# A change to a kernel

A Trainium2 kernel in raw Bass. Each change is traced through the code before it is run; then its result is given, and at the end why.

## The inputs

From the reference program:

~~~python
kernel_name = 'mk_gnn_preln_d4_gnn_r32_c6fd5d'
~~~

The reference program's inputs, by name, type and shape:

~~~text
x: float32 [3125, 64]
src: int32 [103125]
dst: int32 [103125]
edge_attr_64: float32 [103125, 64]
edge_attr_64_n2: float32 [103125, 64]
edge_type_8: int32 [103125]
edge_weight: float32 [103125]
L0_gnn_W_self: float32 [2, 64, 64]
L0_gnn_W_neigh: float32 [2, 64, 64]
L0_gnn_b_neigh: float32 [2, 64]
L1_gnn_a_mu0: float32 [64]
L1_gnn_a_ls0: float32 [64]
L1_gnn_a_mu1: float32 [64]
L1_gnn_a_ls1: float32 [64]
L1_gnn_W0: float32 [64, 64]
L1_gnn_b0: float32 [64]
L1_gnn_W1: float32 [64, 64]
L1_gnn_b1: float32 [64]
L2_gnn_W1l: float32 [64, 320]
L2_gnn_b1l: float32 [320]
L2_gnn_W1r: float32 [64, 320]
L2_gnn_b1r: float32 [320]
L2_gnn_att1: float32 [5, 64]
L2_gnn_bias1: float32 [64]
L2_gnn_W2l: float32 [64, 320]
L2_gnn_b2l: float32 [320]
L2_gnn_W2r: float32 [64, 320]
L2_gnn_b2r: float32 [320]
L2_gnn_att2: float32 [5, 64]
L2_gnn_bias2: float32 [64]
L2_gnn_Wfc: float32 [64, 64]
L2_gnn_bfc: float32 [64]
L3_gnn_W1: float32 [8, 64, 64]
L3_gnn_Q1: float32 [8, 64, 4]
L3_gnn_K1: float32 [8, 64, 4]
L3_gnn_b1: float32 [64]
L3_gnn_W2: float32 [8, 64, 64]
L3_gnn_Q2: float32 [8, 64, 4]
L3_gnn_K2: float32 [8, 64, 4]
L3_gnn_b2: float32 [64]
~~~

## The kernel

This version passes the check below. Parts that the changes do not touch are left out, as marked.

~~~python
import concourse.bass as bass
from concourse import mybir
from concourse.alu_op_type import AluOpType as ALU
from contextlib import ExitStack
F32 = mybir.dt.float32
BF16 = mybir.dt.bfloat16
I32 = mybir.dt.int32
ACT = mybir.ActivationFunctionType
AX = mybir.AxisListType.X
P = 128
N = 3125
E = 103125
D = 64
# ... lines 14 to 30 left out
BANK = 512
R = 8
HA = 5
HR = 4
DR = D // HR
# ... lines 36 to 41 left out
def build(nc, io, out):
    ctx = ExitStack()
    with ctx:
        phase = [0]
        def sb(name, shape, dt=F32, stack=ctx, side=None):
            return stack.enter_context(nc.sbuf_tensor(f"{name}_{phase[0]}", shape, dt, side=side))
        def pb(name, shape, dt=F32, stack=ctx):
            return stack.enter_context(nc.psum_tensor(f"{name}_{phase[0]}", shape, dt))
        def sem(name):
            return ctx.enter_context(nc.semaphore(name))
        meta = io["edge_fields"]
        chunk_row_dram = nc.dram_tensor("chunk_rows", [3, NS], I32, kind="Internal").ap()
        low_rows = nc.dram_tensor("low_rows", [NG, HALF, C], F32, kind="Internal").ap()
        types_dram = nc.dram_tensor("types", [P, 3, NS], I32, kind="Internal").ap()
        node_table = nc.dram_tensor("node_table", [N, D], F32, kind="Internal").ap()
        xl_rows = nc.dram_tensor("xl_rows", [BN, NB, HA * D + HA], F32, kind="Internal").ap()
        xl_table = nc.dram_tensor("xl_table", [N, HA * D + HA], F32, kind="Internal").ap()
        rel_table = nc.dram_tensor("rel_table", [N * R, D + HR], F32, kind="Internal").ap()
        turned_dram = nc.dram_tensor("onehots_turned", [NG, BN, HALF * P], BF16, kind="Internal").ap()
        onehots_dram = nc.dram_tensor("onehots_kept", [NG, P, HALF * BN], F32, kind="Internal").ap()
        stash_a = nc.dram_tensor("stash_a", [NG, P, HALF * (HA * D + HA)], F32, kind="Internal").ap()
        stash_r = nc.dram_tensor("stash_r", [NG, P, HALF * (D + HR)], F32, kind="Internal").ap()
        X = sb("X", [BN, NB, D])
        H = sb("H", [BN, NB, D])
        ident = sb("ident", [P, P])
        ident_b = sb("ident_b", [P, P], BF16)
        pos = sb("pos", [P, P])
        part = sb("part", [P, 1])
        dloc = sb("dloc", [P, NS])
        rows = sb("rows", [1, 2, NS], I32)
        bc_n = sb("bc_n", [BN, 9, D])
# ... lines 73 to 80 stand in the diff
        early = ExitStack()
        key = sb("key", [P, NT, C], F32, early)
        e_ls = sb("e_ls", [P, 4, D], F32, early)
        w0 = sb("w0", [P, 2, D], F32, early)
        w1 = sb("w1", [D, 2, D], F32, early)
        w3t = sb("w3t", [D, 2, R, D], F32, early)
        kq = sb("kq", [D, 2, R, 2, HR], F32, early)
        weight_all = sb("weight_all", [P, NS], F32, early)
        low_all = sb("low_all", [P, NS], F32, early)
        high_all = sb("high_all", [P, NS], F32, early)
        fifth_all = sb("fifth_all", [P, NS], F32, early)
        dve_step = sem("dve_step")
        steps = [0]
        def link(ins):
            steps[0] += 1
            ins.then_inc(dve_step, 1)
            nc.vector.wait_ge(dve_step, steps[0])
        s_const = sem("constants_made")
        s_dst = sem("dst_loaded")
        s_cnt = sem("counts_made")
        s_sum = sem("counts_summed")
        s_idx = sem("row_indices_made")
        s_rowsT = sem("chunk_rows_turned")
# ... lines 104 to 112 left out
        s_x = sem("weights_loaded")
# ... lines 114 to 130 left out
        def norm(act, dve, part_of, st_tiles, scale=None):
# ... lines 132 to 148 left out
            for g in range(NB // NW):
                some = slice(NW * g, NW * (g + 1))
                v.scalar_tensor_tensor(H[:, some, :], cen[:, some, :], 0.0, var[:, some].unsqueeze(2).to_broadcast([BN, NW, D]),
                                       ALU.max, ALU.mult).then_inc(rows_ready.sem, 1)
        def write_rows(sp):
            for g in range(NB // NW):
                sp.wait_ge(rows_ready.sem, rows_ready.at(g + 1))
                sp.dma_start(node_table.rearrange("(b p) f -> p b f", p=BN)[:, NW * g:NW * (g + 1), :],
                             H[:, NW * g:NW * (g + 1), :]).then_inc(nodes_written.sem, 16)
            sp.wait_ge(nodes_written.sem, nodes_written.at(16 * (NB // NW)))
        st = ExitStack()
        with st:
# ... lines 161 to 197 left out
            def slot_of(slot):
                field = {SRC: 0, TYPE: 2, WEIGHT: 3}
                return fields[:, field[slot], :, :] if slot in field else fin[:, slot, :, :]
            ps_cnt = pb("ps_cnt", [P, BANK], F32, st)
            ps_row = pb("ps_row", [P, BANK], F32, st)
            ps_turn = pb("ps_turn", [P, 2, 2 * BANK], F32, st)
            with nc.Block() as block:
                @block.sync
                def _(sp):
                    sp.dma_start(dst_l[:, :], io["dst"].rearrange("(p k) -> p k", p=EP)).then_inc(s_dst, 16)
                    sp.dma_start(X[:, :, :], io["x"].rearrange("(b p) f -> p b f", p=BN)).then_inc(s_rows, 16)
                    for n, name in enumerate(("L0_gnn_b_neigh", "L1_gnn_b0", "L1_gnn_b1", "L2_gnn_bias1", "L2_gnn_bias2", "L2_gnn_bfc", "L3_gnn_b1", "L3_gnn_b2")):
                        for k in range(2 if n == 0 else 1):
                            v = io[name][k] if n == 0 else io[name]
                            sp.dma_start(bc_n[:, n + (k if n == 0 else 1), :], v.partition_broadcast(BN)).then_inc(s_x, 16)
                    for n, name in enumerate(("L1_gnn_a_mu0", "L1_gnn_a_ls0", "L1_gnn_a_mu1", "L1_gnn_a_ls1")):
                        sp.dma_start(e_ls[:, n, :], io[name].partition_broadcast(P)).then_inc(s_x, 16)
                    for n, name in enumerate(("L2_gnn_b1l", "L2_gnn_b1r", "L2_gnn_b2l", "L2_gnn_b2r")):
                        sp.dma_start(w2[D:D + 1, n, :], io[name].rearrange("(o f) -> o f", o=1)).then_inc(s_x, 16)
                    for n, name in enumerate(("L2_gnn_W1l", "L2_gnn_W1r", "L2_gnn_W2l", "L2_gnn_W2r")):
                        sp.dma_start(w2[0:D, n, :], io[name]).then_inc(s_x, 16)
                    for n in range(2):
                        sp.dma_start(att_bc[:, n, :], io[f"L2_gnn_att{n + 1}"].rearrange("h f -> (h f)").partition_broadcast(P)).then_inc(s_x, 16)
# ... lines 221 to 227 stand in the diff
                    sp.dma_start(wfc[:, :], io["L2_gnn_Wfc"]).then_inc(s_x, 16)
                    sp.wait_ge(s_rowsC, 1)
                    for k in range(3):
                        sp.dma_start(chunk_row_dram[k, :].rearrange("(t c) -> t c", t=NT),
                                     rows7[:, k, :]).then_inc(s_rowsD, 16)
                    sp.wait_ge(s_rowsD, 48)
                    sp.dma_start(rows[0:1, :, :], chunk_row_dram[0:2, :].rearrange("k n -> (k n)").rearrange("(a k n) -> a k n", a=1, k=2)).then_inc(s_rowsS, 16)
                    sp.wait_ge(s_rowsS, 16)
                    write_rows(sp)
                    sp.wait_ge(s_x, 16 * 38)
                    sp.wait_ge(s_over, 1)
                    sp.dma_start(low_rows.rearrange("g q c -> (g q) c").rearrange("(t p) c -> p t c", p=P),
                                 over[:, :, :]).then_inc(s_lowD, 16)
                    sp.wait_ge(s_slotC, NREC + 1)
                    sp.dma_start(types_dram[:, 0:2, :], kept).then_inc(s_slotD, 16)
                    sp.dma_start(types_dram[:, 2, :], fifth_all[:, :].bitcast(I32)).then_inc(s_slotD, 16)
                    sp.wait_ge(s_slotD, 32)
                    sp.wait_ge(s_lowD, 16)
                @block.gpsimd
                def _(pool):
                    nc.gpsimd.iota(pos[:, :], [[1, P]], base=0, channel_multiplier=0,
                                   allow_small_or_imprecise_dtypes=True).then_inc(s_const, 1)
                    nc.gpsimd.iota(part[:, :], [[1, 1]], base=0, channel_multiplier=1,
                                   allow_small_or_imprecise_dtypes=True).then_inc(s_const, 1)
                    nc.gpsimd.iota(cid[:, :], [[P, NT]], base=0, channel_multiplier=1,
                                   allow_small_or_imprecise_dtypes=True).then_inc(s_const, 1)
                    nc.gpsimd.memset(ones[:, :], 1.0).then_inc(s_const, 1)
                    pool.wait_ge(s_idx, 1)
                    for t in range(NT):
                        pool.indirect_dma_start(got[:, t, :, :].rearrange("p c a -> p (c a)"), None, meta,
                                                bass.IndirectOffsetOnAxis(e0i[:, t:t + 1], 0)).then_inc(s_got, 16)
                @block.tensor
                def _(pe):
                    pe.wait_ge(s_const, 4)
                    pe.wait_ge(s_cnt, 1)
                    nc.tensor.matmul(ps_cnt[:, 0:NB + 1], ones[0:EP, :], cnt[:, :], start=True, stop=True).then_inc(s_sum, 1)
                    pe.wait_ge(s_idx, 2)
                    for k in range(3):
                        last = nc.tensor.transpose(ps_row[0:NT, k * P:(k + 1) * P], be[:, k, :], ident[:, :])
                    last.then_inc(s_rowsT, 1)
                    for a, slot in enumerate(ORDER):
                        pe.wait_ge(s_slotA, a + 1)
                        if a >= 2:
                            pe.wait_ge(s_slotC, a - 1)
                        for t in range(NT):
                            last = nc.tensor.transpose(ps_turn[:, a % 2, t * P:(t + 1) * P], slot_of(slot)[:, t, :], ident[:, :])
                        last.then_inc(s_slotT, 1)
                @block.scalar
                def _(act):
                    act.wait_ge(s_rowsT, 1)
                    nc.scalar.activation(rows7[:, :, :], ps_row[0:NT, 0:3 * P].rearrange("t (k c) -> t k c", k=3),
                                         ACT.Copy).then_inc(s_rowsC, 1)
                    norm(act, None, "scalar", norm_tiles)
                    for a, slot in enumerate(ORDER):
                        act.wait_ge(s_slotT, a + 1)
                        dest = (src_all[:, :], kept[:, 0, :], dloc[:, :], weight_all[:, :], low_all[:, :], high_all[:, :],
                                kept[:, 1, :].bitcast(F32), fifth_all[:, :])[slot]
                        nc.scalar.activation(dest, ps_turn[:, a % 2, 0:NS], ACT.Copy).then_inc(s_slotC, 1)
                    act.wait_ge(s_x, 16 * 38)
                    for k in (1, 3):
                        last = nc.scalar.activation(e_ls[:, k, :], e_ls[:, k, :], ACT.Exp)
                    last.then_inc(s_slotC, 1)
# ... lines 290 to 295 stand in the diff
                    dve.wait_ge(s_dst, 16)
                    v.memset(cnt[:, 0:1], 0.0)
                    v.memset(cnt[:, NB:NB + 1], float(E // EP))
                    link(v.tensor_copy(dst_f[:, :], dst_l[:, :]))
                    for b in range(1, NB):
                        link(v.tensor_scalar(cmp_l[:, :], dst_f[:, :], float(BN * b), None, ALU.is_lt, ALU.add,
                                             accum_out=cnt[:, b:b + 1]))
                    v.tensor_copy(t_f[:, 0:1], part[:, 0:1]).then_inc(s_cnt, 1)
                    dve.wait_ge(s_sum, 1)
                    link(v.tensor_copy(first[:, :], ps_cnt[:, 0:NB + 1]))
                    link(v.tensor_tensor(nb[:, :], first[:, 1:NB + 1], first[:, 0:NB], ALU.subtract))
                    link(v.tensor_scalar(t_i[:, :], nb[:, :], float(C - 1), None, ALU.add))
                    link(v.tensor_scalar(t_j[:, :], t_i[:, :], 7, None, ALU.arith_shift_right))
                    link(v.tensor_scalar(nch[:, :], t_j[:, :], 1.0, None, ALU.max))
                    link(v.tensor_tensor_scan(cs[:, :], ones[:, 0:NB], nch[:, :], 0.0, ALU.mult, ALU.add))
                    link(v.tensor_tensor(cs[:, :], cs[:, :], nch[:, :], ALU.subtract))
                    link(v.scalar_tensor_tensor(pad[:, :], cs[:, :], float(C), first[:, 0:NB], ALU.mult, ALU.subtract))
                    v.memset(dpad[:, 0:1], 0.0)
                    link(v.tensor_tensor(dpad[:, 1:NB], pad[:, 1:NB], pad[:, 0:NB - 1], ALU.subtract))
                    link(v.tensor_tensor(cmp[:, :, :], cid[:, :].unsqueeze(2).to_broadcast([P, NT, NB]),
                                         cs[:, :].unsqueeze(1).to_broadcast([P, NT, NB]), ALU.is_ge))
                    link(v.tensor_reduce(be[:, 0, :], cmp[:, :, :], AX, ALU.add))
                    link(v.tensor_scalar(be[:, 0, :], be[:, 0, :], -1.0, None, ALU.add))
# ... lines 319 to 342 left out
                    v.scalar_tensor_tensor(fin[:, SRC_TYPE, :, :], a_src, float(R), fields[:, 2, :, :], ALU.mult, ALU.add).then_inc(s_slotA, 1)
# ... lines 344 to 446 left out
        def keep_index(act, IDX, index, i, k):
            nc.scalar.activation(IDX[:, k, :], index[:, bass.ds(i * U + HALF * k, HALF)], ACT.Copy).then_inc(index_kept.sem, 1)
# ... lines 449 to 483 left out
        def dense(cat, k, pieces, take, before=None, after=None, sp_program=None, between=None, act_between=None, also=None, slices=None):
            phase[0] += 1
            es = ExitStack()
            with es:
# ... lines 488 to 490 left out
                with nc.Block() as block:
# ... lines 492 to 535 left out
                    def _(act):
                        for b in range(NB):
# ... lines 538 to 540 left out
                            nc.scalar.activation(catT[0:k, b % 2, 0:BN], ps_t[0:k, b % 2, 0:BN], ACT.Copy).then_inc(copied_b.sem, 1)
# ... lines 542 to 563 left out
        def split_table(HP, rest):
            v = nc.vector
            by_feature = H[:, :, :].rearrange("p (b a) f -> p a f b", a=FIVE)
# ... lines 567 to 576 left out
        def load_low_row(sp, LR, i, k, fetch=FETCH):
# ... lines 578 to 626 left out
        def weighted_sums(CAT, inv_deg, has, hist):
            phase[0] += 1
            es = ExitStack()
            with es:
# ... lines 631 to 656 left out
                with nc.Block() as block:
# ... lines 658 to 672 left out
                    def _(act):
                        for k in range(K):
                            keep_index(act, IDX, src_all, 0, k)
                        with act.Fori(0, TURNS) as i:
                            for k in range(K):
# ... lines 678 to 682 left out
                                else:
                                    act.wait_ge(onehots_in[k].sem, onehots_in[k].at(16 * i + 16))
                                    nc.scalar.activation(SN[:, group_of(k), :], S[:, group_of(k), :], ACT.Copy).then_inc(narrow_made.sem, 1)
                                    act.wait_ge(turned.sem, turned.at(n + 1))
                                    act.wait_ge(stashed[k].sem, stashed[k].at(16 * i))
                                    nc.scalar.activation(ST[0:BN, group_of(k), :], ps_T[0:BN, :, :], ACT.Copy).then_inc(turned_copied.sem, 1)
# ... lines 689 to 691 left out
                                nc.scalar.activation(W[:, k, :], weight_all[:, bass.ds(i * U + HALF * k, HALF)], ACT.Copy).then_inc(weights_kept.sem, 1)
# ... lines 693 to 695 left out
                                for q in range(HALF):
                                    last = nc.scalar.activation(M[:, HALF * k + q, 0:D], G[:, HALF * k + q, :], ACT.Copy,
# ... lines 698 to 701 left out
                    def _(dve):
# ... lines 703 to 728 left out
                        link(v.tensor_copy(CAT[:, :, 0:D], H[:, :, :]))
# ... lines 730 to 917 left out
        with ls:
# ... lines 919 to 921 left out
            for l in range(2):
                weighted_sums(CAT, inv_deg, has, l == 0)
                def take(dve, b, ps, l=l):
                    return nc.vector.tensor_tensor(H[:, b, :], ps[:, 0, 0:D], bc_n[:, l, :], ALU.add)
                def between(dve, b):
                    ready_rows(dve, b, lambda some: nc.vector.tensor_scalar(H[:, some, :], H[:, some, :], 0.0, None, ALU.max))
                def after(dve):
                    link(nc.vector.tensor_tensor(X[:, :, :], X[:, :, :], H[:, :, :], ALU.add))
                if l == 0:
                    dense(CAT[:, :, :], 2 * D, [w0[:, l, :]], take, None, None, write_rows, between)
                    rows_over()
                else:
                    dense(CAT[:, :, :], 2 * D, [w0[:, l, :]], take, None, after)
        ls = ExitStack()
        with ls:
# ... lines 937 to 941 left out
            for l in range(2):
                attribute_sums(AGG, io["edge_attr_64" if l == 0 else "edge_attr_64_n2"], e_ls[:, 2 * l, :], e_ls[:, 2 * l + 1, :], norm_of[:, 1, :])
                exps = sem(f"softmax_exps_{l}")
                def take(dve, b, ps, l=l):
                    return nc.vector.tensor_tensor(H[:, b, :], ps[:, 0, 0:D], bc_n[:, 2 + l, :], ALU.add)
                def between(dve, b):
                    ready_rows(dve, b, lambda some: nc.vector.scalar_tensor_tensor(
                        H[:, some, :], H[:, some, :], 0.0, norm_of[:, 0, some].unsqueeze(2).to_broadcast([BN, NW, D]), ALU.max, ALU.mult))
                def after(dve):
                    v = nc.vector
                    link(v.tensor_reduce(red[:, :], H[:, :, :], AX, ALU.max))
                    link(v.tensor_tensor(H[:, :, :], H[:, :, :], bcd(red[:, :]), ALU.subtract))
                if l == 0:
                    dense(AGG[:, :, :], D, [w1[:, l, :]], take, None, None, write_rows, between)
                    rows_over()
                else:
                    dense(AGG[:, :, :], D, [w1[:, l, :]], take, None, after)
            with nc.Block() as block:
                @block.scalar
                def _(act):
                    nc.scalar.activation(H[:, :, :], H[:, :, :], ACT.Exp).then_inc(exps, 1)
                @block.vector
                def _(dve):
                    v = nc.vector
                    dve.wait_ge(exps, 1)
                    link(v.tensor_reduce(red[:, :], H[:, :, :], AX, ALU.add))
                    link(v.reciprocal(red[:, :], red[:, :]))
                    link(v.tensor_tensor(H[:, :, :], H[:, :, :], bcd(red[:, :]), ALU.mult))
                    link(v.tensor_tensor(X[:, :, :], X[:, :, :], H[:, :, :], ALU.add))
# ... lines 971 to 974 left out
        def segments_phase():
            phase[0] += 1
            es = ExitStack()
            with es:
# ... lines 979 to 986 left out
                ps_w = pb("ps_w", [P, BANK], F32, es)
                ends_made, ends_turned, links_made, links_turned, masks_made, masks_stored, products = (once(x) for x in (
                    "ends_made", "ends_turned", "links_made", "links_turned", "masks_made", "masks_stored", "weight_products"))
                with nc.Block() as block:
                    @block.vector
                    def _(dve):
                        v = nc.vector
                        link(v.tensor_copy(ends[:, 0, :, :], key[:, :, 0].unsqueeze(2).to_broadcast([P, NT, HA])))
                        v.tensor_copy(ends[:, 1, :, :], key[:, :, C - 1].unsqueeze(2).to_broadcast([P, NT, HA])).then_inc(ends_made, 1)
                        v.memset(masks[:, CONT, :, 0:1], 0.0)
                        link(v.tensor_tensor(masks[:, CONT, :, 1:C], key[:, :, 1:C], key[:, :, 0:C - 1], ALU.is_equal))
                        link(v.tensor_scalar(masks[:, PEN_L, :, :], masks[:, CONT, :, :], -1.0, -FAR, ALU.add, ALU.mult))
                        v.memset(masks[:, PEN_R, :, C - 1:C], FAR)
                        link(v.tensor_copy(masks[:, PEN_R, :, 0:C - 1], masks[:, PEN_L, :, 1:C]))
                        link(v.tensor_scalar(masks[:, LAST, :, 0:C - 1], masks[:, CONT, :, 1:C], -1.0, 1.0, ALU.mult, ALU.add))
                        dve.wait_ge(ends_turned, 1)
                        link(v.tensor_copy(ends_r[:, :, :], ps_r[0:HA, :, 0:NS]))
                        link(v.tensor_tensor(single[:, :], ends_r[:, 0, :], ends_r[:, 1, :], ALU.is_equal))
                        v.memset(row_m[:, LINK_C, 0:1], 0.0)
                        v.memset(link_n[:, NS - 1:NS], 0.0)
                        link(v.tensor_tensor(row_m[:, LINK_C, 1:NS], ends_r[:, 0, 1:NS], ends_r[:, 1, 0:NS - 1], ALU.is_equal))
                        link(v.tensor_copy(link_n[:, 0:NS - 1], row_m[:, LINK_C, 1:NS]))
                        link(v.tensor_tensor(row_m[:, ROW_C, :], row_m[:, LINK_C, :], single[:, :], ALU.mult))
                        link(v.tensor_scalar(row_m[:, ROW_L, :], row_m[:, ROW_C, :], -1.0, -FAR, ALU.add, ALU.mult))
                        link(v.tensor_scalar(row_m[:, LINK_L, :], row_m[:, LINK_C, :], -1.0, -FAR, ALU.add, ALU.mult))
                        link(v.tensor_scalar(row_m[:, LINK_R, :], link_n[:, :], -1.0, -FAR, ALU.add, ALU.mult))
                        link(v.tensor_tensor(single[:, :], single[:, :], link_n[:, :], ALU.mult))
                        link(v.tensor_scalar(row_m[:, ROW_R, :], single[:, :], -1.0, -FAR, ALU.add, ALU.mult))
                        dve.sem_inc(links_made, 1)
                        dve.wait_ge(links_turned, 1)
                        link(v.tensor_scalar(masks[:, LAST, :, C - 1], ps_c[:, 0:NT * HA].rearrange("p (t h) -> p t h", h=HA)[:, :, 0],
# ... lines 1018 to 1024 stand in the diff
                        for k in range(2):
                            for t in range(NT):
                                last = nc.tensor.transpose(ps_r[0:HA, k, t * P:(t + 1) * P], ends[:, k, t, :], ident[:, :])
                        last.then_inc(ends_turned, 1)
                        for l in range(2):
                            for k in range(2):
                                for r in range(R):
                                    n = ((l * 2 + k) * R + r) * HR
                                    last = nc.tensor.matmul(ps_w[0:D, n:n + HR], w3t[:, l, r, :], kq[:, l, r, k, :], start=True, stop=True)
                        last.then_inc(products, 1)
                        pe.wait_ge(links_made, 1)
                        for t in range(NT):
                            last = nc.tensor.transpose(ps_c[:, t * HA:(t + 1) * HA], link_n[:, t * P:(t + 1) * P], ident[0:HA, 0:HA])
                        last.then_inc(links_turned, 1)
                    @block.sync
                    def _(sp):
                        sp.wait_ge(masks_made, 1)
                        sp.dma_start(masks_dram, masks[:, :, :, :].rearrange("p m t c -> p (m t c)")).then_inc(masks_stored, 16)
                        sp.dma_start(row_masks_dram, row_m[:, :, :].rearrange("p m c -> p (m c)")).then_inc(masks_stored, 16)
            return masks_stored
        sm_masks_in = Counted("masks_loaded")
        sm_turned_in = Counted("scores_turned")
# ... lines 1047 to 1061 left out
        def softmax_phase(SCORE, heads, leaky, with_self, masks):
            phase[0] += 1
            es = ExitStack()
            with es:
# ... lines 1066 to 1081 left out
                with nc.Block() as block:
# ... lines 1083 to 1115 left out
                    def _(act):
                        for n, (tile, h) in enumerate(fields):
                            act.wait_ge(sm_turned_in.sem, sm_turned_in.at(n + 1))
                            nc.scalar.activation(tile[:, h, :], ps_t[:, n % 2, 0:NS], ACT.Copy).then_inc(sm_copied_in.sem, 1)
# ... lines 1120 to 1127 left out
                        for n, (place, _, _) in enumerate(leaving):
                            act.wait_ge(sm_turned_out.sem, sm_turned_out.at(n + 1))
                            nc.scalar.activation(SCORE[:, :, place], ps_t[:, n % 2, 0:NS], ACT.Copy).then_inc(sm_copied_out.sem, 1)
# ... lines 1131 to 1230 left out
        rows_kept = Counted("turned_rows_kept", 1)
# ... lines 1232 to 1243 left out
        def pair_scores(SCORE, XR, l, masks):
# ... lines 1245 to 1253 left out
            with es:
# ... lines 1255 to 1263 left out
                with nc.Block() as block:
# ... lines 1265 to 1308 left out
                    def _(act):
                        for k in range(K):
                            keep_index(act, IDX, src_all, 0, k)
                        def widen(i, m):
# ... lines 1313 to 1316 left out
                            nc.scalar.activation(SW[0:BN, j % WIDE:j % WIDE + 2, :], ST[0:BN, j:j + 2, :], ACT.Copy).then_inc(widened.sem, 1)
                        def turn(i, last_turn):
                            for m in range(PT):
                                act.wait_ge(dest_made.sem, dest_made.at(PT * i + m + 1))
                                nc.scalar.activation(SCORE[:, bass.ds(i * U + 2 * m, 2), HA:2 * HA], ps_Z[:, m % 2, :, GW:PW],
                                                     ACT.Copy).then_inc(self_kept.sem, 1)
# ... lines 1323 to 1377 left out
                    c.over(NCH // 2)
                index_kept.over(GROUPS + K)
                for c in (mult_made, reduced, scored):
                    c.over(NCH // QD)
        def relation_scores(SCORE, XQ, src_type, types, fifths, l, masks):
            phase[0] += 1
            FR = D + HR
            ONE = 1
            LAST_J = HALF - ONE
            es = ExitStack()
            with es:
                IDX = sb("index", [P, K, HALF], I32, es)
                G = sb("gathered_rows", [P, U, FR], F32, es)
                ST = sb("onehots_turned", [P, U, P], BF16, es)
                T1 = sb("onehots_type", [P, K, HALF, 3 * R], F32, es)
                PQ = sb("picked", [P, K, HALF, 3 * R, HR], F32, es)
                thrice = sb("types_thrice", [P, 3 * R], F32, es)
                RED = sb("query_scores", [P, K, HALF, HR], F32, es)
                LR = sb("low_rows", [P, K, P], F32, es)
                OT = sb("low_onehots", [P, K, ONE, FIVE, P], BF16, es)
                HI = sb("fifth_onehots", [P, K, ONE, FIVE], F32, es)
                HP = sb("table_parts", [BN, 3, FIVE, D, FIVE], BF16, es)
# ... lines 1400 to 1406 stand in the diff
                ps_Q = pb("ps_Q", [P, 2, BANK], F32, es)
                ps_G = pb("ps_G", [P, 2, BANK], F32, es)
                ps_W = pb("ps_W", [P, 2 * BANK], F32, es)
                ps_X = pb("ps_X", [P, BANK], F32, es)
                ids = pb("ps_ids", [P, BANK], F32, es)
                by_type = w3[:, l, :, :].rearrange("i r f -> i f r")
                keys_by_type = wkq[:, l, 0, :, :].rearrange("i r h -> i h r")
                with nc.Block() as block:
                    @block.sync
                    def _(sp):
                        def turn(i, last_turn):
                            for k in range(K):
                                chunks_free(sp, i, k)
                                load_turned(sp, ST, i, k)
                                if not last_turn:
                                    load_low_row(sp, LR, i + 1, k, ONE)
                        for k in range(K):
                            load_low_row(sp, LR, 0, k, ONE)
                        load_masks(sp, masks)
                        with sp.Fori(0, TURNS - 1) as i:
                            turn(i, False)
                        turn(TURNS - 1, True)
                        for c in stashed:
# ... lines 1430 to 1434 left out
                    def _(pe):
                        def turn_rows(i, k):
# ... lines 1437 to 1440 left out
                            pe.wait_ge(rows_kept.sem, rows_kept.at(n))
                            pe.sem_inc(pe_seen, 1)
                            nc.tensor.transpose(ps_X[0:D, 0:P], XF[:, k % 2, :], ident[:, :]).then_inc(rows_turned.sem, 1)
                        def rows_by_type(i, k):
                            i, k = i + k // K, k % K
                            n = K * i + k
                            pe.wait_ge(rows_kept.sem, rows_kept.at(n + 1))
                            pe.wait_ge(typed_picked.sem, typed_picked.at(n))
                            nc.tensor.matmul(ps_W[:, 0:D * R], XT[:, k % 2, :], by_type, start=True, stop=True)
                            nc.tensor.matmul(ps_W[:, D * R:FR * R], XT[:, k % 2, :], keys_by_type, start=True, stop=True).then_inc(typed_made.sem, 1)
# ... lines 1451 to 1461 left out
                                last.then_inc(dest_made.sem, 1)
                                if not (last_turn and k + 1 >= K):
                                    rows_by_type(i, k + 1)
                                if not (last_turn and k + 2 >= K):
                                    turn_rows(i, k + 2)
                                if not (last_turn and k + 3 >= K):
                                    fetch_rows(pe, OT, HP, ps_G, i, k + 3, ONE)
                        for c in (chunk_done, *stashed, bank_picked, row_picked, low_made, rows_kept, typed_picked):
                            nc.tensor.nop().then_inc(c.sem, c.credit)
                        pe.wait_ge(table_split.sem, table_split.at(1))
                        fetch_rows(pe, OT, HP, ps_G, 0, 0, ONE)
                        fetch_rows(pe, OT, HP, ps_G, 0, 1, ONE)
                        turn_rows(0, 0)
                        fetch_rows(pe, OT, HP, ps_G, 0, 2, ONE)
                        turn_rows(0, 1)
                        rows_by_type(0, 0)
                        with pe.Fori(0, TURNS - 1) as i:
                            turn(i, False)
                        turn(TURNS - 1, True)
                    @block.scalar
                    def _(act):
                        def keep_turned(i, k):
                            i, k = i + k // K, k % K
# ... lines 1485 to 1491 stand in the diff
                                    keep_turned(i, k + 2)
                                act.wait_ge(row_typed.sem, row_typed.at(K * i + k + 1))
                                act.wait_ge(gathered[k].sem, gathered[k].at(16 * LAST_J * (i + 1)))
                                act.sem_inc(act_seen, 1)
                                act.dma_start(stash_r[bass.ds(K * i + k, 1), :, :].rearrange("o p r -> (o p) r"),
                                              G[:, group_of(k), :].rearrange("p c f -> p (c f)")).then_inc(stashed[k].sem, 16)
                                keep_index(act, IDX, src_type, i + 1, k)
                        for c in (typed_made,):
                            act.sem_inc(c.sem, c.credit)
                        for k in range(K):
                            keep_index(act, IDX, src_type, 0, k)
                        for k in range(2):
                            keep_turned(0, k)
                        with act.Fori(0, TURNS - 1) as i:
                            turn(i, False)
                        turn(TURNS - 1, True)
                    @block.vector
                    def _(dve):
                        v = nc.vector
                        def types_at(i, k):
                            i, k = i + k // K, k % K
                            v.tensor_tensor(T1[:, k, :, :], thrice[:, :].unsqueeze(1).to_broadcast([P, HALF, 3 * R]),
                                            types[:, bass.ds(i * U + HALF * k, HALF)].unsqueeze(2).to_broadcast([P, HALF, 3 * R]), ALU.is_equal).then_inc(leaky_made.sem, 1)
                        def pick_type(i, k):
# ... lines 1516 to 1520 left out
                            v.tensor_tensor(WB[:, :, :], ps_W[:, 0:FR * R].rearrange("p (f r) -> p f r", r=R),
                                            T1[:, k, LAST_J, 0:R].unsqueeze(1).to_broadcast([P, FR, R]), ALU.mult).then_inc(typed_picked.sem, 1)
# ... lines 1523 to 1530 left out
                        def turn(i, last_turn):
                            for k in range(K):
                                n = K * i + k
                                dve.wait_ge(leaky_made.sem, leaky_made.at(n + 1))
                                dve.wait_ge(dest_made.sem, dest_made.at(n + 1))
                                v.tensor_tensor(PQ[:, k, :, :, :].rearrange("p (b c) x h -> p b (c x) h", b=2),
                                                ps_Q[:, :, 0:QH * QW].rearrange("p b (x h) -> p b x h", h=HR),
                                                T1[:, k, :, :].rearrange("p (b c) x -> p b (c x)", b=2).unsqueeze(3).to_broadcast([P, 2, QH * 3 * R, HR]),
                                                ALU.mult).then_inc(mult_made.sem, 1)
                                dve.wait_ge(mult_made.sem, mult_made.at(n + 1))
                                v.tensor_reduce(RED[:, k, :, :], PQ[:, k, :, :, :].rearrange("p c x h -> p c h x"), AX, ALU.add).then_inc(reduced.sem, 1)
                                if not (last_turn and k + 1 >= K):
                                    types_at(i, k + 1)
                                    pick_type(i, k + 1)
                                if not last_turn:
                                    make_low_onehots(dve, LR, OT, HI, ids, i, k + 4, ONE, fifths)
                                if not (last_turn and k + 3 >= K):
                                    pick_row(i, k + 3)
                                dve.wait_ge(gathered[k].sem, gathered[k].at(16 * LAST_J * (i + 1)))
                                dve.wait_ge(reduced.sem, reduced.at(n + 1))
                                dve.wait_ge(row_typed.sem, row_typed.at(n + 1))
                                v.tensor_tensor(SCORE[:, bass.ds(i * U + HALF * k, HALF), :], RED[:, k, :, :],
                                                G[:, group_of(k), D:FR], ALU.add).then_inc(chunk_done.sem, HALF)
# ... lines 1554 to 1559 stand in the diff
                        for k in range(K):
                            make_low_onehots(dve, LR, OT, HI, ids, 0, k, ONE, fifths)
                        for k in range(3):
                            pick_row(0, k)
                        types_at(0, 0)
                        pick_type(0, 0)
                        with dve.Fori(0, TURNS - 1) as i:
                            turn(i, False)
                        turn(TURNS - 1, True)
                for c in (*loaded, *stashed):
                    c.over(16 * TURNS)
                for c in gathered:
                    c.over(16 * LAST_J * TURNS)
                chunk_done.over(NCH)
                index_kept.over(GROUPS + K)
                for c in (dest_made, leaky_made, mult_made, reduced, rows_turned, rows_kept, typed_made, typed_picked, row_typed):
                    c.over(GROUPS)
                picks_over(ONE)
        def shared_sums(SUM, SCORE, heads, width, stash, with_self, last_load=None):
            phase[0] += 1
            out_w = D + heads
            HT = 4
            LT = GROUPS // HT
            arrived = loaded
            es = ExitStack()
            with es:
# ... lines 1586 to 1595 left out
                with nc.Block() as block:
# ... lines 1597 to 1656 left out
                    if with_self:
                        @block.scalar
                        def _(act):
                            with act.Fori(0, LT) as i:
                                for h in range(HT):
                                    act.wait_ge(msg_made.sem, msg_made.at(HT * i + h - 1))
                                    nc.scalar.activation(SH[:, h % 2, :, :], SCORE[:, bass.ds(HALF * (HT * i + h), HALF), DH:heads], ACT.Copy).then_inc(shares_kept.sem, 1)
                                    act.wait_ge(shares_kept.sem, shares_kept.at(HT * i + h + 1))
                                    act.wait_ge(arrived[h].sem, arrived[h].at(16 * i + 16))
                                    for q in range(HALF):
                                        for k in range(DH, heads):
                                            nc.scalar.activation(PR[:, h % 2, q, k, :], G[:, HALF * h + q, k * D:(k + 1) * D], ACT.Copy,
# ... lines 1669 to 1708 left out
        for l in range(2):
# ... lines 1710 to 1713 left out
            with ls:
# ... lines 1715 to 1717 left out
                with xs:
# ... lines 1719 to 1722 left out
                    with xt:
# ... lines 1724 to 1742 left out
                        def take_xr(act, b, ps_o):
                            for of in (b - 1, b) if b == NB - 1 else (b - 1,) if b > 0 else ():
                                act.wait_ge(multiplied_b.sem, multiplied_b.at(of + 1))
                                nc.scalar.activation(XRv[:, of, 0:GW], ps_o[0:BN, of % 2, 1, 0:GW], ACT.Copy).then_inc(xr_taken.sem, 1)
# ... lines 1747 to 1768 left out
                        dense(H[:, :, :], D, [WA[:, 0, :], WA[:, 1, :]], take, before, None, store, between, take_xr, xr_taken,
# ... lines 1770 to 1789 left out
                def own_rows(dve, g, SUM=SUM, XL=XL, lone=lone, xl_back=xl_back, l=l):
# ... lines 1791 to 1804 left out
                    link(v.tensor_scalar(H[:, some, :], heads[:, :, 0, :], 0.0, None, ALU.max))
# ... lines 1806 to 1811 left out
        with AGG_s:
            def take(dve, b, ps):
                v = nc.vector
                return v.tensor_tensor(H[:, b, :], ps[:, 0, 0:D], bc_n[:, 6, :], ALU.add)
            def after(dve):
                link(nc.vector.tensor_tensor(X[:, :, :], X[:, :, :], H[:, :, :], ALU.add))
            dense(H[:, :, :], D, [wfc[:, :]], take, None, after, load_types, slices=own_rows)
        hold.close()
        norm_phase()
        for l in range(2):
            FR = D + HR
            ls = ExitStack()
            with ls:
                phase[0] += 1
                SCORE = sb("score", [P, NS, HR], F32, ls)
                xs = ExitStack()
                with xs:
                    XQ = sb("query_parts", [BN, NB * 3 * R * HR], BF16, xs)
                    XQv = XQ[:, :].rearrange("p (b s f) -> p b s f", s=3, f=R * HR)
                    xt = ExitStack()
                    with xt:
                        T3 = sb("rel_rows", [BN, NB, R, FR], F32, xt)
                        Q3 = sb("queries", [BN, NB * R * HR], F32, xt)
                        Q3v = Q3[:, :].rearrange("p (b f) -> p b f", b=NB)
                        rel_stored = once("rel_stored")
                        def take(dve, b, ps, T3=T3, Q3v=Q3v):
                            v = nc.vector
                            v.tensor_copy(T3[:, b, :, 0:D], ps[:, 0, :].rearrange("p (r f) -> p r f", f=D))
                            v.tensor_copy(T3[:, b, :, D:FR], ps[:, 1, 0:R * HR].rearrange("p (r h) -> p r h", h=HR))
                            return v.tensor_copy(Q3v[:, b, :], ps[:, 1, R * HR:2 * R * HR])
                        def between(dve, b, XQv=XQv, Q3v=Q3v):
                            if b % NW != NW - 1:
                                return
                            v = nc.vector
                            some = slice(b + 1 - NW, b + 1)
                            dve.wait_ge(taken_b.sem, taken_b.at(b + 1))
                            for k in range(3):
                                link(v.tensor_copy(XQv[:, some, k, :], Q3v[:, some, :]))
                                if k < 2:
                                    link(v.tensor_tensor(Q3v[:, some, :], Q3v[:, some, :], XQv[:, some, k, :], ALU.subtract))
                        def store(sp, T3=T3, rel_stored=rel_stored):
                            for g in range(NB // NW):
                                sp.wait_ge(taken_b.sem, taken_b.at(NW * (g + 1)))
# ... lines 1855 to 1861 stand in the diff
                    relation_scores(SCORE, XQ, kept_types[:, 0, :], kept_types[:, 1, :].bitcast(F32), kept_types[:, 2, :].bitcast(F32), l, masks)
                softmax_phase(SCORE, HR, True, False, masks)
                kept.close()
                SUM = sb("sums", [BN, NB, D + HR], F32, ls)
                shared_sums(SUM, SCORE, HR, FR, stash_r, False)
                with nc.Block() as block:
                    @block.vector
                    def _(dve):
                        v = nc.vector
                        link(v.tensor_scalar(SUM[:, :, D:], SUM[:, :, D:], TINY, None, ALU.add))
                        link(v.reciprocal(SUM[:, :, D:], SUM[:, :, D:]))
                        link(v.tensor_tensor(H[:, :, :].rearrange("p b (h f) -> p b h f", h=HR), SUM[:, :, 0:D].rearrange("p b (h f) -> p b h f", h=HR),
                                             SUM[:, :, D:].unsqueeze(3).to_broadcast([BN, NB, HR, DR]), ALU.mult))
                        link(v.tensor_tensor(H[:, :, :], H[:, :, :], bcn(bc_n[:, 7 + l, :]), ALU.add))
                        if l == 0:
                            link(v.tensor_scalar(H[:, :, :], H[:, :, :], 0.0, None, ALU.max))
                        else:
                            link(v.tensor_tensor(X[:, :, :], X[:, :, :], H[:, :, :], ALU.add))
        s_out = sem("out_stored")
        with nc.Block() as block:
            @block.sync
            def _(sp):
                sp.dma_start(out.rearrange("(b p) f -> p b f", p=BN), X[:, :, :]).then_inc(s_out, 16)
# ... lines 1885 to 1887 left out
def kernel(**inputs):
# ... lines 1889 to 1893 left out
    arrays, io = {}, {}
    def give(name, a):
        a = _np.ascontiguousarray(a)
        arrays[f"in_{name}_dram"] = a
        io[name] = nc.dram_tensor(f"in_{name}_dram", a.shape, _mybir.dt.from_np(a.dtype), kind="ExternalInput").ap()
# ... lines 1899 to 1912 left out
    build(nc, io, out)
    r = _run(nc, [arrays], core_ids=[0])
    return r.results[0]["out_0_dram"]
~~~

## The check

Each version is built for the chip and then run in the instruction-level simulator with its race detector on. The run must end, and the outputs must be finite and agree with the reference within bounds. A version can fail by a data race, a semaphore race, a deadlock, NaN or inf, wrong values, a read of memory that it has not written, or a refusal by the build. The simulator fills memory that was never written with NaN and refuses most reads of bytes that still belong to an earlier tile.

## Change 1, to the kernel above

~~~diff
--- before.py
+++ after.py
@@ -73,8 +73,8 @@
         att_bc = sb("att_bc", [P, 2, HA * D])
         w2 = sb("w2", [D + 1, 4, HA * D])
         wfc = sb("wfc", [D, D])
-        w3 = sb("w3", [D, 2, R, D])
-        wkq = sb("wkq", [D, 2, 2, R, HR])
+        w3 = sb("w3", [P, 2, R, D])
+        wkq = sb("wkq", [P, 2, 2, R, HR])
         deg_in = sb("deg_in", [BN, NB])
         deg_out = sb("deg_out", [BN, NB])
         src_all = sb("src_all", [P, NS], I32)
@@ -221,7 +221,7 @@
                         sp.dma_start(w0[0:D, n, :], io["L0_gnn_W_self_T"][n]).then_inc(s_x, 16)
                         sp.dma_start(w0[D:P, n, :], io["L0_gnn_W_neigh_T"][n]).then_inc(s_x, 16)
                         sp.dma_start(w1[:, n, :], io[f"L1_gnn_W{n}"]).then_inc(s_x, 16)
-                        sp.dma_start(w3[:, n, :, :], io[f"L3_gnn_W{n + 1}"].rearrange("r i o -> i r o")).then_inc(s_x, 16)
+                        sp.dma_start(w3[0:D, n, :, :], io[f"L3_gnn_W{n + 1}"].rearrange("r i o -> i r o")).then_inc(s_x, 16)
                         sp.dma_start(w3t[:, n, :, :], io[f"L3_gnn_W{n + 1}_T"].rearrange("r i o -> i r o")).then_inc(s_x, 16)
                         sp.dma_start(kq[:, n, :, 0, :], io[f"L3_gnn_K{n + 1}"].rearrange("r i o -> i r o")).then_inc(s_x, 16)
                         sp.dma_start(kq[:, n, :, 1, :], io[f"L3_gnn_Q{n + 1}"].rearrange("r i o -> i r o")).then_inc(s_x, 16)
@@ -290,6 +290,8 @@
                 @block.vector
                 def _(dve):
                     v = nc.vector
+                    for w in (w3[D:P, :, :, :], wkq[D:P, :, :, :, :]):
+                        v.memset(w, 0.0)
                     dve.wait_ge(s_const, 4)
                     link(v.tensor_scalar(ident[:, :], pos[:, :], part[:, 0:1], None, ALU.is_equal))
                     link(v.tensor_copy(ident_b[:, :], ident[:, :]))
@@ -1018,7 +1020,7 @@
                                              -1.0, 1.0, ALU.mult, ALU.add))
                         dve.sem_inc(masks_made, 1)
                         dve.wait_ge(products, 1)
-                        link(v.tensor_copy(wkq[:, :, :, :, :].rearrange("p l k r h -> p (l k r h)"), ps_w[0:D, 0:4 * R * HR]))
+                        link(v.tensor_copy(wkq[0:D, :, :, :, :].rearrange("p l k r h -> p (l k r h)"), ps_w[0:D, 0:4 * R * HR]))
                     @block.tensor
                     def _(pe):
                         pe.wait_ge(ends_made, 1)
@@ -1400,7 +1402,7 @@
                 rest = sb("table_rest", [BN, FIVE, D, FIVE], F32, es)
                 BR = sb("rows_by_feature", [P, 2, D, FIVE], F32, es)
                 XF = sb("fetched_rows", [P, 2, D], F32, es)
-                XT = sb("fetched_turned", [D, 2, P], F32, es)
+                XT = sb("fetched_turned", [P, 2, P], F32, es)
                 WB = sb("rows_by_type", [P, FR, R], F32, es)
                 QH = HALF // 2
                 QW = 3 * R * HR
@@ -1485,7 +1487,7 @@
                             n = K * i + k
                             act.wait_ge(rows_turned.sem, rows_turned.at(n + 1))
                             act.wait_ge(typed_made.sem, typed_made.at(n - 1))
-                            nc.scalar.activation(XT[:, k % 2, :], ps_X[0:D, 0:P], ACT.Copy).then_inc(rows_kept.sem, 1)
+                            nc.scalar.activation(XT[0:D, k % 2, :], ps_X[0:D, 0:P], ACT.Copy).then_inc(rows_kept.sem, 1)
                         def turn(i, last_turn):
                             for k in range(K):
                                 if not (last_turn and k + 2 >= K):
@@ -1554,6 +1556,7 @@
                         for c in (rows_turned, row_typed):
                             dve.sem_inc(c.sem, c.credit)
                         link(v.memset(SCORE[:, NCH:NS, :], 0.0))
+                        link(v.memset(XT[D:P, :, :], 0.0))
                         link(v.tensor_copy(thrice[:, :].rearrange("p (s r) -> p s r", r=R), pos[:, 0:R].unsqueeze(1).to_broadcast([P, 3, R])))
                         make_ids(ids)
                         split_table(HP, rest[:, :, :, :])
@@ -1855,7 +1858,7 @@
                                 sp.dma_start(rel_table.rearrange("(b p r) w -> p b (r w)", p=BN, r=R)[:, NW * g:NW * (g + 1), :],
                                              T3[:, NW * g:NW * (g + 1), :, :].rearrange("p b r w -> p b (r w)")).then_inc(rel_stored, 16)
                             sp.wait_ge(rel_stored, 16 * (NB // NW))
-                        dense(H[:, :, :], D, [w3[:, l, :, :].rearrange("p r f -> p (r f)"), wkq[:, l, :, :, :].rearrange("p k r h -> p (k r h)")],
+                        dense(H[:, :, :], D, [w3[0:D, l, :, :].rearrange("p r f -> p (r f)"), wkq[0:D, l, :, :, :].rearrange("p k r h -> p (k r h)")],
                               take, None, None, store, between)
                     kept = ExitStack()
                     masks = sb("masks", [P, 4, NS], F32, kept, "right")
~~~

### Trace

1. The diff, hunk by hunk.
- Hunk 1: `w3` and `wkq` grow from 64 to 128 partitions; free size unchanged.
- Hunk 2: the weight DMA now writes `w3[0:D, n]`; still 16 on `s_x`.
- Hunk 3: two unlinked `v.memset` on `w3[D:P]` and `wkq[D:P]` at the head of the first vector program; no semaphore.
- Hunk 4: the copy out of `ps_w[0:D]` writes `wkq[0:D]`.
- Hunk 5: `XT` grows to `[P, 2, P]`.
- Hunk 6: the ScalarE copy writes `XT[0:D, k % 2, :]` from `ps_X[0:D, 0:P]`.
- Hunk 7: `link(v.memset(XT[D:P, :, :], 0.0))` in the vector program of `relation_scores`; one more step on `dve_step`.
- Hunk 8: `dense` receives `w3[0:D, l]` and `wkq[0:D, l]`.
- Unchanged text with new meaning: `by_type`, `keys_by_type` and `XT[:, k % 2, :]` in `rows_by_type` now span 128 partitions.

2. Space. Per partition `w3` holds 2·8·64·4 = 4096 bytes, `wkq` 2·2·8·4·4 = 512, `XT` 2·128·4 = 1024. Only the partition count changes, and a tensor on fewer partitions already reserves its bytes on all 128. No address moves and nothing grows.

3. Hunk 2. The source `rearrange("r i o -> i r o")` is [64, 8, 64], and so is `w3[0:D, n, :, :]`. The DMA count is unchanged, so `wait_ge(s_x, 16 * 38)` still stands.

4. Hunk 3, legality. Both memsets are fp32 SBUF writes starting at partition 64, 64 partitions wide, taken from dim 0: 1024 and 128 elements per partition. The passing code already slices `w2[D:D + 1]` and `w0[D:P]` for DMA, which says nothing for VectorE; the operand here covers two whole quadrants, 64 to 127, with a contiguous free pattern and an aligned start.

5. Hunk 3, concurrent accesses. Question: does the memset overlap the sync queue's DMA into `w3`? The DMA writes partitions 0 to 63 and the memset writes 64 to 127: disjoint bytes. The two memsets touch different tensors. The next VectorE instruction writes `ident` and reads `pos` and `part`, after `dve.wait_ge(s_const, 4)`; it shares no byte with them. Unlinked memsets followed by a linked instruction are the form of `v.memset(cnt[:, 0:1], 0.0)` further down. The hazard that the Trainium skill's page "VectorE: DVE Perf Modes" describes needs two SBUF tensor inputs starting in different quadrants, and a memset has no input.

6. Hunk 3, first reader. `w3[D:P]` and `wkq[D:P]` are read only through `by_type` and `keys_by_type`, in layer 3, many blocks later. After the memsets the same engine runs dozens of `link` steps, each waiting on the completion of a later VectorE instruction. The Trainium skill's page "PSUM — Partial Sum Buffer" gives VectorE a strict FIFO queue, and the VectorE page reports that one intervening instruction or a semaphore removes the stale read. From there chains such as `s_cnt` to `pe.wait_ge(s_cnt, 1)` carry the order to TensorE. Both tensors live on `ctx`, so the zeros survive. Any other reader of `w3` or `wkq` in the omitted lines cannot be seen; the printed uses are hunks 2, 4, 8 and the two views.

7. Hunk 4. Destination `wkq[0:D]` flattened is [64, 2·2·8·4 = 128]; source `ps_w[0:D, 0:4 * R * HR]` is [64, 128]. The shapes agree, and the write leaves the zeros in partitions 64 to 127 alone.

8. The matmuls in `rows_by_type`. The stationary operand `XT[:, k % 2, :]` is [128, 128]; `by_type` is [128, 64, 8], 512 columns, into `ps_W[:, 0:512]`, one bank. `keys_by_type` is [128, 4, 8], 32 columns, into `ps_W[:, 512:544]` (`FR * R` = 68·8 = 544), the second bank. Contraction 128 matches on both operands and fills the array. Output shapes and banks are as before. Rows 64 to 127 add 0·0, so the sums equal the old ones provided both sides hold zeros; a NaN on either side would spread, which makes step 10 the deciding one.

9. Hunk 6. `XT[0:D, k % 2, :]` is [64, 128], like `ps_X[0:D, 0:P]`. With n = K·i + k, trips n = 0 and 1 fill slots 0 and 1; trip n = 2 overwrites slot 0 after `typed_made.at(n - 1)`, the count reached by the matmul pair of n = 0; the last trip follows the same rule. These waits are untouched. The copy writes partitions 0 to 63 and the hunk 7 memset partitions 64 to 127, so no byte is shared.

10. Hunk 7, order against the first TensorE read. `XT` is allocated anew for each l, and the memset sits inside `relation_scores`, so both slots are zeroed for l = 0 and l = 1. Question: can `rows_by_type(0, 0)` read `XT[D:P, 0, :]` before the memset lands? The vector program runs `link(v.memset(XT[D:P, :, :], 0.0))`: increment on completion, then `nc.vector.wait_ge(dve_step, steps[0])`. Only after that wait come the `thrice` copy, `make_ids(ids)` and `split_table(HP, rest[:, :, :, :])`. TensorE executes `pe.wait_ge(table_split.sem, table_split.at(1))` before its first `fetch_rows` and before `rows_by_type(0, 0)`. The increment of `table_split` lies in omitted lines; the printed part of `split_table` opens with `v = nc.vector`, and it produces the `HP` that `fetch_rows` consumes. A second chain is printed further: `rows_by_type` waits `rows_kept.at(n + 1)`, raised by the ScalarE copy, which waits `rows_turned.at(n + 1)`, raised by the transpose of `XF`. `XF` holds rows picked after the fetch, and `pick_row(0, k)` stands in the vector program below the memset. Both routes start from VectorE work issued after the link's wait.

11. Hunk 7, the count on `dve_step`. `link` raises `steps[0]` at trace time and waits for that value. The new call stands outside `dve.Fori`, so it runs exactly once per call, and later links take the next numbers. Its neighbours write `SCORE[:, NCH:NS, :]` and `thrice`, neither overlapping `XT`. The bytes of `XT[D:P]` belonged to tensors of earlier blocks, as did those of every tensor on `es`; the write is the first access under the new name and comes at the same point as the `SCORE` memset. Later trips never write partitions 64 to 127 again.

12. Hunk 8. The pieces are [64, 512] and [64, 2·8·4 = 64], matching `catT[0:k]` with k = D. `dense` computes what it computed before.

13. Weighing. The change pads a contraction from 64 to 128 with zeros on both operands. Shapes, banks, DMA counts and space hold. The riskiest new access is the TensorE read of `XT[D:P, 0, :]` in `rows_by_type(0, 0)`; it is closed by the link on the memset, followed by `split_table`, and `pe.wait_ge(table_split.sem, table_split.at(1))`. Next in risk are the unlinked memsets of hunk 3, closed by the links that follow on VectorE. The residual doubt is an unseen use of `w3` or `wkq` at the old shape. The forecast is a pass.

Verdict before the run: it passes the check (chance of passing: 88 in 100).

### Result

The version passed the check. It also gave the right result on a Trainium2 chip.

## Why change 1 passed

A near version failed with a data race:

~~~text
RaceCondition: Serialization hazard (Pool instruction with Q7 core 4 writing SBUF partitions 64-79 then Pool instruction with Q7 core 0 writing SBUF partitions 64-79): the earlier instruction is Pool instruction #9 and engine Pool is only synchronized with Pool instructions through #4 when the current instruction issues; two Q7 cores both reading, or both writing, the same 16 SBUF partitions at the same time can corrupt data and hang the Pool engine (seen on trn2 hardware). Make the Pool engine wait for the earlier instruction's completion before it issues the current one.
Earlier instruction:
[cut]
~~~

From that version to this one:

~~~diff
--- before.py
+++ after.py
@@ -253,6 +253,4 @@
                                    allow_small_or_imprecise_dtypes=True).then_inc(s_const, 1)
                     nc.gpsimd.memset(ones[:, :], 1.0).then_inc(s_const, 1)
-                    for w in (w3[D:P, :, :, :], wkq[D:P, :, :, :, :]):
-                        nc.gpsimd.memset(w, 0.0)
                     pool.wait_ge(s_idx, 1)
                     for t in range(NT):
@@ -293,4 +291,6 @@
                 def _(dve):
                     v = nc.vector
+                    for w in (w3[D:P, :, :, :], wkq[D:P, :, :, :, :]):
+                        v.memset(w, 0.0)
                     dve.wait_ge(s_const, 4)
                     link(v.tensor_scalar(ident[:, :], pos[:, :], part[:, 0:1], None, ALU.is_equal))
~~~

The weakest place was the zeroing of `w3[D:P]` and `wkq[D:P]`: two memsets with no semaphore. The near version issued them as `nc.gpsimd.memset(w, 0.0)` straight after `nc.gpsimd.memset(ones[:, :], 1.0)`. The rule comes from the message: two Q7 cores writing the same 16 partitions at once are a hazard on trn2, whatever the bytes. Cores count from the operand's start partition. With start 0, partitions 64-79 fall to core 4; with start 64, to core 0. The message is cut before naming the pair; the later one (core 0) is one of the two memsets that start at partition 64, the earlier one (core 4) is one of the Pool writes before them that start at partition 0 (the three `iota` calls or the `ones` memset), and no Pool wait stands between them. In the passing kernel the printed Pool compute instructions all start at partition 0, so each core keeps its own 16 partitions.

This version issues `v.memset(w, 0.0)` on VectorE, which has no Q7 cores. The DMA writes `w3[0:D]`, disjoint bytes, and the `link` steps that follow precede any TensorE read.

The other pad, `XT[D:P]`, is zeroed under `link` before `split_table`, and TensorE passes `pe.wait_ge(table_split.sem, table_split.at(1))` before `rows_by_type(0, 0)`. Zeros on both operands leave the sums unchanged.

The trace in hindsight. Steps 5, 6 and 10 decided it: disjoint partitions, the `link` steps after the VectorE memsets, and the wait on `table_split`. The trace never noted that the choice of VectorE over GpSimd keeps the start-64 memsets safe. Step 10 rested on left-out lines, the increment of `table_split` and the body of `pick_row`; step 9 on the unprinted credit of `typed_made`; step 11 on a guess about the earlier owners of `XT`'s bytes. The pass settles the doubt of steps 6 and 13, an unseen use of `w3` or `wkq` at the old shape; the chip run gave the right result.

To carry over. When a change adds a memset on a partition slice that starts above 0, check the engine: on GpSimd, an unwaited neighbour with another start partition that writes some of the same partitions puts two Q7 cores on the same 16 partitions, even in different tensors. On VectorE, as on GpSimd, check that a completion wait or an explicit drain lies between the memset and the first reader.
